# A change to a kernel

A Trainium2 kernel in raw Bass. Each change is traced through the code before it is run; then its result is given, and at the end why.

## The inputs

From the reference program:

~~~python
kernel_name = 'mk_hybrid_d1_jaxref_r4_32e7fc'
~~~

The reference program's inputs, by name, type and shape:

~~~text
L0_attn_a_x: float32 [4, 512, 512]
L0_attn_a_w_in: float32 [6144, 512]
L0_attn_a_w_out: float32 [512, 2048]
L0_attn_b_Wqa: float32 [512, 384]
L0_attn_b_Wqb: float32 [384, 2048]
L0_attn_b_Wkva: float32 [512, 192]
L0_attn_b_Wkvb: float32 [128, 3072]
L0_attn_b_Wo: float32 [2048, 512]
L0_ffn_gate_w: float32 [512, 8]
L0_ffn_w1: float32 [8, 512, 256]
L0_ffn_b1: float32 [8, 256]
L0_ffn_w2: float32 [8, 256, 512]
L0_ffn_b2: float32 [8, 512]
L0_ffn_shared_w1: float32 [512, 512]
L0_ffn_shared_b1: float32 [512]
L0_ffn_shared_w2: float32 [512, 512]
L0_ffn_shared_b2: float32 [512]
~~~

## The kernel

This version passes the check below. Parts that the changes do not touch are left out, as marked.

~~~python
from contextlib import ExitStack
import numpy as np
import concourse.bass as bass
from concourse import mybir
F32 = mybir.dt.float32
F32R = mybir.dt.float32r
ALU = mybir.AluOpType
ACT = mybir.ActivationFunctionType
AX = mybir.AxisListType
P = 128
D = 512
KD = D // P
B = 4
S = 512
NT = S // P
H = 16
DH = 128
HALF = 64
QUARTER = 32
KQ = 3
E = 8
NE = E + 2
HF = 256
KH = HF // P
SCALE = float(DH) ** -0.5
EPS = 1e-5
BIG = 1.0e30
FLT_MAX = 3.0e38
HI, LO = 0, 1
PT_AT = [0, 512, 1152, 1024]
PT_MOV = [(0, 0, 512), (512, 128, 384), (1152, 256, 256), (896, 256, 256)]
PT_ZERO = 896
PT_COLS = 1408
S_AT = [0, 128, 384, 768]
S_COLS = 1280
def product(nc, out, hi, lo, mov_hi, mov_lo, first, last):
    nc.tensor.matmul(out, hi, mov_hi, start=first, stop=False)
    nc.tensor.matmul(out, hi, mov_lo, start=False, stop=False)
    return nc.tensor.matmul(out, lo, mov_hi, start=False, stop=last)
def constants(nc, pool, m):
    nc.gpsimd.memset(m.ident[:, :], 0.0).then_inc(m.const_set, 1)
# ... lines 42 to 54 left out
CONSTS = 4 + E + 2 + 2
def norm_bank(m, r, t):
    return m.bank[(6 if r == 0 else 3) + t % 2]
def norm_stats_vector(nc, dve, m, n, r, b):
    c = B * r + b
    for t in range(NT):
        nc.vector.bn_stats(m.stats[:, b, t, :], m.x[:, b * NT + t, :]).then_inc(n.stats_done, 1)
    for t in range(NT):
        dve.wait_ge(n.stats_done, c * NT + t + 1)
        nc.vector.bn_aggr(m.moments[:, b, t, :], m.stats[:, b, t, :]).then_inc(n.moments_done, 1)
    dve.wait_ge(n.moments_done, NT * (c + 1))
    nc.vector.tensor_scalar_add(m.var[:, b, :], m.moments[:, b, :, 1], EPS).then_inc(n.var_done, 1)
    square, product_, factor = (m.newt[:, b, i, :] for i in range(3))
    dve.wait_ge(n.root_done, c + 1)
    nc.vector.reciprocal(m.rstd0[:, b, :], m.root[:, b, :]).then_inc(n.newton, 1)
    dve.wait_ge(n.newton, 5 * c + 1)
    nc.vector.tensor_tensor(square, m.rstd0[:, b, :], m.rstd0[:, b, :], ALU.mult).then_inc(n.newton, 1)
    dve.wait_ge(n.newton, 5 * c + 2)
    nc.vector.tensor_tensor(product_, square, m.var[:, b, :], ALU.mult).then_inc(n.newton, 1)
    dve.wait_ge(n.newton, 5 * c + 3)
    nc.vector.tensor_scalar(factor, product_, -0.5, 1.5, ALU.mult, ALU.add).then_inc(n.newton, 1)
    dve.wait_ge(n.newton, 5 * c + 4)
    nc.vector.tensor_tensor(m.rstd[:, b, :], m.rstd0[:, b, :], factor, ALU.mult).then_inc(n.newton, 1)
    dve.wait_ge(n.newton, 5 * c + 5)
def normalise(nc, dve, m, n, r, b, t):
    done = NT * (B * r + b) + t
    if done >= 2:
        dve.wait_ge(n.turned, done - 1)
    nc.vector.tensor_scalar(m.xn[:, t % 2, :], m.x[:, b * NT + t, :], m.moments[:, b, t, 0:1],
                            m.rstd[:, b, t:t + 1], ALU.subtract, ALU.mult).then_inc(n.normed, 1)
def norm_start_vector(nc, dve, m, n, r, b):
    normalise(nc, dve, m, n, r, b, 0)
    normalise(nc, dve, m, n, r, b, 1)
def norm_tile_vector(nc, dve, m, n, r, b, t):
    dve.wait_ge(n.xt_hi, NT * (B * r + b) + t + 1)
    at = (slice(None), b, slice(None), slice(t * P, t * P + P))
    nc.vector.tensor_tensor(m.xT[LO][at], norm_bank(m, r, t)[:, :].rearrange("p (k n) -> p k n", k=KD),
                            m.xT[HI][at].bitcast(F32), ALU.subtract).then_inc(n.xt_lo, 1)
    if t + 2 < NT:
        normalise(nc, dve, m, n, r, b, t + 2)
def norm_root_scalar(nc, act, m, n, r, b):
    act.wait_ge(n.var_done, B * r + b + 1)
    nc.scalar.activation(m.root[:, b, :], m.var[:, b, :], ACT.Sqrt).then_inc(n.root_done, 1)
def norm_tile_scalar(nc, act, m, n, r, b, t):
    act.wait_ge(n.turned, NT * (B * r + b) + t + 1)
    nc.scalar.activation(m.xT[HI][:, b, :, t * P:t * P + P],
                         norm_bank(m, r, t)[:, :].rearrange("p (k n) -> p k n", k=KD),
                         ACT.Copy).then_inc(n.xt_hi, 1)
def norm_tile_tensor(nc, pe, m, n, r, b, t):
    done = NT * (B * r + b) + t
    pe.wait_ge(n.normed, done + 1)
    if done >= 2:
        pe.wait_ge(n.xt_lo, done - 1)
    for k in range(KD):
        last = nc.tensor.transpose(norm_bank(m, r, t)[:, k * P:k * P + P],
                                   m.xn[:, t % 2, k * P:k * P + P], m.ident[:, :])
    last.then_inc(n.turned, 1)
OPEN = -1
def nothing(*_):
    pass
def scores_of(m, t):
    n = max(256, (t + 1) * P)
    return m.bank[max(t - 1, 0)][:, (256 if t == 1 else 0):(256 if t == 1 else 0) + n], n
def attend_tensor(nc, pe, m, a, mla, input_ready, first=nothing, after=nothing):
    parts = 3
    def keys(b):
        return (m.xT[HI][:, b, KQ, :], m.xT[LO][:, b, KQ, :]) if mla else (m.k[HI][:, :], m.k[LO][:, :])
    def scores(u, b):
        pe.wait_ge(a.q_lo, u + 1)
        pe.wait_ge(a.k_lo, u + 1)
        k_hi, k_lo = keys(b)
        for t in range(NT):
            out, n = scores_of(m, t)
            at = slice(t * P, t * P + P)
            product(nc, out, m.q[HI][:, at], m.q[LO][:, at], k_hi[:, 0:n], k_lo[:, 0:n],
                    True, True).then_inc(a.scores_done, 1)
    def turn(u):
        pe.wait_ge(a.probs_ready, NT * (u + 1))
        for group in ((0,), (1,), (3, 2)):
            col = 0
            for j in group:
                for t in range(j, NT):
                    last = nc.tensor.transpose(m.bank[min(j, 2)][:, col:col + P],
                                               m.s[:, S_AT[t] + j * P:S_AT[t] + j * P + P], m.ident[:, :])
                    col += P
            last.then_inc(a.pt_done, 1)
    def times_v(u):
        pe.wait_ge(a.v_lo, u + 1)
        for j in range(NT):
            if j < 3:
                pe.wait_ge(a.pt_lo, 3 * u + j + 1)
            src, q0, n = PT_MOV[j]
            at = slice(j * DH, j * DH + DH)
            last = product(nc, m.bank[5][:, q0:q0 + n], m.v[HI][:, at], m.v[LO][:, at],
                           m.pt_hi[:, src:src + n], m.pt_lo[:, src:src + n], j == 0, j == NT - 1)
        last.then_inc(a.av_done, 1)
    def output(v, slot, tiles):
        if tiles[0] == 0:
            pe.wait_ge(a.o_lo, v + 1)
        for t in tiles:
            ge(pe, a.y_added, NT * v + t - 1)
            at = slice(t * P, t * P + P)
            product(nc, m.bank[6 + t % 2][:, :], m.o[HI][:, at], m.o[LO][:, at],
                    m.wo[HI][:, slot, :], m.wo[LO][:, slot, :], True, True).then_inc(a.y_done, 1)
    def project_q(s, h, b):
# ... lines 160 to 166 left out
        else:
            ge(pe, a.vt_copied, s)
        kn = KQ if mla else KD
        for k in range(kn):
            at = slice(k * DH, k * DH + DH)
# ... lines 172 to 187 left out
    def project_v(s, h, b):
        if b == 0:
            pe.wait_ge(a.w_lo, parts * h + 3)
        pe.wait_ge(a.q_lo, s + 1)
        for k in range(KD):
            at = slice(1024 + k * DH, 1024 + k * DH + DH)
            last = product(nc, m.bank[3][:, :], m.w[HI][:, at], m.w[LO][:, at],
                           m.xT[HI][:, b, k, :], m.xT[LO][:, b, k, :], k == 0, k == KD - 1)
        last.then_inc(a.proj_done, 1)
    def combine(s, h):
        pe.wait_ge(a.w_lo, parts * h + 3)
        pe.wait_ge(a.nope_out, s + 1)
        pe.wait_ge(a.rope_out, s + 1)
        product(nc, m.bank[3][:, :], m.w[HI][:, 576:576 + DH], m.w[LO][:, 576:576 + DH],
                m.w[HI][:, 1024:1536], m.w[LO][:, 1024:1536], True, True).then_inc(a.combined, 1)
    def turn_v(s):
        pe.wait_ge(a.vt_copied, s + 1)
        pe.wait_ge(a.k_lo, s + 1)
        for t in range(NT):
            last = nc.tensor.transpose(m.bank[4][:, t * DH:t * DH + DH], m.vt[:, t * P:t * P + P], m.ident[:, :])
        last.then_inc(a.v_turned, 1)
    def step(h, b, n1, n2, new=True, hook=nothing):
        s = 4 * h + b
        u, v = s - 1, s - 2
        bu, slot = (b - 1) % B, (h if b >= 2 else h - 1) % 2
        if n1:
            scores(u, bu)
        if isinstance(h, int) and h == 0:
            input_ready(b)
        if new and mla:
            project_q(s, h, b)
        if n2:
            if b == 2:
                pe.wait_ge(a.wo_lo, h + 1)
            output(v, slot, (0, 1))
        if new and not mla:
            project_q(s, h, b)
        hook(b, 0)
        if n1:
            turn(u)
        if new:
            project_k(s, h, b)
            hook(b, 1)
            if not mla:
                project_v(s, h, b)
                hook(b, 2)
            elif b == 0:
                combine(s, h)
        if n2 and mla:
            output(v, slot, (2, 3))
        if n1:
            times_v(u)
        if n2 and not mla:
            output(v, slot, (2, 3))
        if new and not mla:
            turn_v(s)
        hook(b, 3)
# ... lines 245 to 252 left out
    step(H, 0, True, True, new=False)
    after(1)
    step(H, 1, False, True, new=False)
def attend_scalar(nc, act, m, a, mla, free, first=nothing, mid=nothing, after=nothing):
    parts = weight_parts(mla)
    proj = 2 if mla else 3
# ... lines 259 to 286 left out
    def exps(u, b):
        for t in range(NT):
            act.wait_ge(a.masked, NT * u + t + 1)
            at = m.s[:, S_AT[t]:S_AT[t] + (t + 1) * P]
            nc.scalar.activation(at, at, ACT.Exp, bias=m.top[:, b, t:t + 1], scale=-1.0,
                                 accum_out=m.rowsum[:, b, t:t + 1]).then_inc(a.probs_ready, 1)
    def probs_hi(u):
        for g, (dst, n, src) in enumerate(((0, 512, 0), (512, 384, 1), (1024, 384, 2))):
            act.wait_ge(a.pt_done, 3 * u + g + 1)
            nc.scalar.activation(m.pt_hi[:, dst:dst + n], m.bank[src][:, 0:n], ACT.Copy).then_inc(a.pt_hi, 1)
    def step(h, b, n1, new=True, mid=None, hook=nothing):
        s = 4 * h + b
        u, bu = s - 1, (b - 1) % B
# ... lines 300 to 322 left out
        if new:
            act.wait_ge(a.proj_done, proj * s + 2)
            if mla:
                nc.scalar.activation(m.xT[HI][0:HALF, b, KQ, :], m.bank[4][0:HALF, :], ACT.Copy).then_inc(a.k_hi, 1)
                if b == 0:
                    act.wait_ge(a.combined, h + 1)
# ... lines 329 to 365 left out
    step(H, 0, True, new=False, mid=lambda: mid(1))
    after(1)
def attend_vector(nc, dve, m, a, mla, first=nothing, mid=nothing, after=nothing):
    proj = 2 if mla else 3
    def mask_and_max(u, b):
        for t in range(NT):
            out, _ = scores_of(m, t)
            n = (t + 1) * P
            nc.vector.tensor_tensor_reduce(
                out=m.s[:, S_AT[t]:S_AT[t] + n], in0=out[:, 0:n], in1=m.mask[:, S - n:S], scale=-SCALE,
                scalar=FLT_MAX, op0=ALU.add, op1=ALU.min, accum_out=m.top[:, b, t:t + 1]).then_inc(a.masked, 1)
    def add_output(v, b, tiles):
        for t in tiles:
            dve.wait_ge(a.y_done, NT * v + t + 1)
            xt = m.x[:, b * NT + t, :]
            nc.vector.scalar_tensor_tensor(out=xt, in0=m.bank[6 + t % 2][:, :], scalar=m.inv[:, b, t:t + 1],
                                           in1=xt, op0=ALU.mult, op1=ALU.add).then_inc(a.y_added, 1)
    def probs_lo(u):
        for g, (dst, n, src) in enumerate(((0, 512, 0), (512, 384, 1), (1024, 384, 2))):
            dve.wait_ge(a.pt_hi, 3 * u + g + 1)
            nc.vector.tensor_tensor(m.pt_lo[:, dst:dst + n], m.bank[src][:, 0:n],
                                    m.pt_hi[:, dst:dst + n].bitcast(F32), ALU.subtract).then_inc(a.pt_lo, 1)
    def rest(out, bank, hi, done):
        return nc.vector.tensor_tensor(out, bank, hi.bitcast(F32), ALU.subtract).then_inc(done, 1)
    def step(h, b, n1, n2, new=True, mid=None, hook=nothing):
        s = 4 * h + b
        u, v, bu, bv = s - 1, s - 2, (b - 1) % B, (b - 2) % B
        if n1:
            dve.wait_ge(a.scores_done, NT * (u + 1))
        if n2:
            nc.vector.reciprocal(m.inv[:, bv, :], m.rowsum[:, bv, :]).then_inc(a.inverted, 1)
        if n1:
            mask_and_max(u, bu)
        if new and mla:
            dve.wait_ge(a.proj_done, proj * s + 1)
            ge(dve, a.rope_added, s)
            rotate(nc, m, m.bank[3]).then_inc(a.rope_out, 1)
        if n2:
            dve.wait_ge(a.inverted, v + 1)
            add_output(v, bv, (0, 1))
        if mid:
            mid()
        hook(b, OPEN)
        if new and not mla:
            dve.wait_ge(a.q_hi, s + 1)
            rest(m.q[LO][:, :], m.bank[3][:, :], m.q[HI][:, :], a.q_lo)
        hook(b, 0)
        if n1:
            probs_lo(u)
        if new:
            dve.wait_ge(a.k_hi, s + 1)
            if mla:
                rest(m.xT[LO][0:HALF, b, KQ, :], m.bank[4][0:HALF, :], m.xT[HI][0:HALF, b, KQ, :], a.k_lo)
                if b == 0:
                    dve.wait_ge(a.wo_hi, h + 1)
                    flat = m.bank[3][:, :].rearrange("p (a n) -> p a n", a=1)
                    rest(m.wo[LO][:, one(h % 2), :], flat, m.wo[HI][:, one(h % 2), :], a.wo_lo)
            else:
                rest(m.k[LO][:, :], m.bank[4][:, :], m.k[HI][:, :], a.k_lo)
            hook(b, 1)
            hook(b, 2)
        if n2:
            add_output(v, bv, (2, 3))
        if n1:
            dve.wait_ge(a.o_hi, u + 1)
            rest(m.o[LO][:, :], m.bank[5][:, :], m.o[HI][:, :], a.o_lo)
        if new and not mla:
            dve.wait_ge(a.v_hi, s + 1)
            rest(m.v[LO][:, :], m.bank[4][:, :], m.v[HI][:, :], a.v_lo)
        hook(b, 3)
# ... lines 436 to 440 left out
    for b in range(B):
        step(H - 1, b, True, True, mid=(lambda: mid(0)) if b == B - 1 else None)
    after(0)
    step(H, 0, True, True, new=False, mid=lambda: mid(1))
    after(1)
    step(H, 1, False, True, new=False)
def weight_parts(mla):
    if mla:
        return ((0, 384), (0, 384)), ((384, 576), (512, 704)), ((0, 512), (1024, 1536))
    return tuple(((512 * i, 512 * i + 512),) * 2 for i in range(3))
def attend_gpsimd(nc, pool, m, a, mla):
    def rest_w(h, part):
        pool.wait_ge(a.w_hi, 3 * h + part + 1)
        src, dst = weight_parts(mla)[part]
        at = slice(dst[0], dst[1])
        raw = m.wo_raw if mla and part == 2 else m.w_raw
        nc.gpsimd.tensor_tensor(m.w[LO][:, at], raw[:, src[0]:src[1]], m.w[HI][:, at].bitcast(F32),
                                ALU.subtract).then_inc(a.w_lo, 1)
    def rest_wo(h):
        pool.wait_ge(a.wo_hi, h + 1)
        at = one(h % 2)
        nc.gpsimd.tensor_tensor(m.wo[LO][:, at, :], m.wo_raw[:, 0:D].rearrange("p (a n) -> p a n", a=1),
                                m.wo[HI][:, at, :].bitcast(F32), ALU.subtract).then_inc(a.wo_lo, 1)
    def head(h):
        if not mla or isinstance(h, int) and h == 0:
            for part in range(3):
                rest_w(h, part)
        if not mla:
            rest_wo(h)
            return
        for b in range(B):
            s = 4 * h + b
            pool.wait_ge(a.rope_out, s + 1)
            ge(pool, a.q_lo, s)
            ge(pool, a.v_lo, s)
            if b == 0:
                pool.wait_ge(a.w_lo, 3 * (h + 1))
            nc.gpsimd.tensor_tensor(m.qf[HALF:P, :], m.ra[HALF:P, :], m.rb[HALF:P, :],
                                    ALU.add).then_inc(a.rope_added, 1)
            ahead = b == B - 1 and not last_head(h)
            if ahead:
                pool.wait_ge(a.rope_added, s + 1)
                rest_w(h + 1, 0)
            pool.wait_ge(a.q_hi, s + 1)
            nc.gpsimd.tensor_tensor(m.q[LO][:, :], m.qf[:, :], m.q[HI][:, :].bitcast(F32),
                                    ALU.subtract).then_inc(a.q_lo, 1)
            if ahead:
                rest_w(h + 1, 1)
                rest_w(h + 1, 2)
            pool.wait_ge(a.v_hi, s + 1)
            nc.gpsimd.tensor_tensor(m.v[LO][:, :], m.ctok[:, b, :], m.v[HI][:, :].bitcast(F32),
                                    ALU.subtract).then_inc(a.v_lo, 1)
    head(0)
    with pool.Fori(1, H - 1 if mla else H) as h:
        head(h)
    if mla:
        head(H - 1)
def load_head(sp, m, a, w_dram, wo_dram, h):
    sp.dma_start(m.w_raw[:, 0:w_dram.shape[2]], w_dram[one(h), :, :].rearrange("h p n -> p (h n)")).then_inc(a.w_loaded, 16)
    sp.dma_start(m.wo_raw[:, 0:D], wo_dram[one(h), :, :].rearrange("h p n -> p (h n)")).then_inc(a.wo_loaded, 16)
def attend_sync(nc, sp, m, a, mla, w_dram, wo_dram):
    with sp.Fori(1, H) as h:
        sp.wait_ge(a.w_lo, 3 * h)
        if not mla:
            sp.wait_ge(a.wo_lo, h)
        load_head(sp, m, a, w_dram, wo_dram, h)
def last_head(h):
    return isinstance(h, int) and h == H - 1
def one(i):
    return slice(i, i + 1) if isinstance(i, int) else bass.ds(i, 1)
def ge(eng, sem, value):
    if not isinstance(value, int) or value > 0:
        eng.wait_ge(sem, value)
def rotate(nc, m, bank):
    e, o = HALF, HALF + QUARTER
    nc.vector.tensor_tensor(m.ra[e:P, :], bank[e:P, :], m.rope[e:P, 0, :], ALU.mult)
    nc.vector.tensor_tensor(m.rb[e:o, :], bank[o:P, :], m.rope[o:P, 1, :], ALU.mult)
    return nc.vector.tensor_tensor(m.rb[o:P, :], bank[e:o, :], m.rope[e:o, 1, :], ALU.mult)
LATENT_BANK = [0, 1, 2, 5, 6]
def latent_tensor(nc, pe, m, l, input_ready, first):
    for b in range(B):
        input_ready(b)
        for c in range(KQ + 2):
            if b == 0 and c == 0:
                pe.wait_ge(l.w_lo, 1)
            if b == 0 and c == KQ:
                pe.wait_ge(l.w_lo, 2)
            if b:
                if c <= KQ:
                    pe.wait_ge(l.lo, (KQ + 1) * (b - 1) + c + 1)
                else:
                    pe.wait_ge(l.rope_out, b)
            for k in range(KD):
                at = slice(k * 384 + c * P, k * 384 + c * P + P) if c < KQ else \
                    slice(k * 192 + HALF * (c - KQ), k * 192 + HALF * (c - KQ) + P)
                w = m.w if c < KQ else m.wo1
                last = product(nc, m.bank[LATENT_BANK[c]][:, :], w[HI][:, at], w[LO][:, at],
                               m.xT[HI][:, b, k, :], m.xT[LO][:, b, k, :], k == 0, k == KD - 1)
            last.then_inc(l.done, 1)
            if c:
                first(b, c - 1)
        pe.wait_ge(l.ckv_out, b + 1)
        ge(pe, l.tok_out, b)
        for t in range(NT):
            last = nc.tensor.transpose(m.bank[7][:, t * P:t * P + P], m.ckv32[:, t * P:t * P + P], m.ident[:, :])
        last.then_inc(l.tok_done, 1)
    pe.wait_ge(l.lo, (KQ + 1) * B)
    pe.wait_ge(l.rope_lo, B)
def latent_scalar(nc, act, m, l, f, first):
    act.wait_ge(l.w_loaded, 16)
    act.wait_ge(f.up_done, KH * B * NE)
    nc.scalar.activation(m.w[HI][:, :], m.w_raw[:, :], ACT.Copy).then_inc(l.w_hi, 1)
    act.wait_ge(l.wkva_loaded, 16)
    act.wait_ge(f.y_done, NT * B * NE)
    nc.scalar.activation(m.wo1[HI][:, 0:768], m.wo_raw[:, 0:768], ACT.Copy).then_inc(l.w_hi, 1)
    for b in range(B):
        for i in range(OPEN, NT):
            first(b, i)
        act.wait_ge(l.done, (KQ + 2) * b + KQ + 1)
        nc.scalar.activation(m.ckv32[:, :], m.bank[5][:, :], ACT.Copy).then_inc(l.ckv_out, 1)
        act.wait_ge(l.done, (KQ + 2) * (b + 1))
        for c in range(KQ + 1):
            out = m.xT[HI][:, b, c, :] if c < KQ else m.ckv[HI][:, b, :]
            nc.scalar.activation(out, m.bank[LATENT_BANK[c]][:, :], ACT.Copy).then_inc(l.hi, 1)
        act.wait_ge(l.rope_added, b + 1)
        nc.scalar.activation(m.xT[HI][HALF:P, b, KQ, :], m.qf[HALF:P, :], ACT.Copy).then_inc(l.rope_hi, 1)
        act.wait_ge(l.tok_done, b + 1)
        nc.scalar.activation(m.ctok[:, b, :], m.bank[7][:, :], ACT.Copy).then_inc(l.tok_out, 1)
def latent_vector(nc, dve, m, l, first):
    for b in range(B):
        for i in range(OPEN, NT):
            first(b, i)
        dve.wait_ge(l.done, (KQ + 2) * (b + 1))
        ge(dve, l.rope_added, b)
        rotate(nc, m, m.bank[6]).then_inc(l.rope_out, 1)
        for c in range(KQ + 1):
            dve.wait_ge(l.hi, (KQ + 1) * b + c + 1)
            lo, hi = (m.xT[LO][:, b, c, :], m.xT[HI][:, b, c, :]) if c < KQ else (m.ckv[LO][:, b, :], m.ckv[HI][:, b, :])
            nc.vector.tensor_tensor(lo, m.bank[LATENT_BANK[c]][:, :], hi.bitcast(F32), ALU.subtract).then_inc(l.lo, 1)
def latent_gpsimd(nc, pool, m, l):
# ... lines 581 to 583 left out
    for b in range(B):
# ... lines 585 to 590 left out
        pool.wait_ge(l.rope_hi, b + 1)
        nc.gpsimd.tensor_tensor(m.xT[LO][HALF:P, b, KQ, :], m.qf[HALF:P, :],
                                m.xT[HI][HALF:P, b, KQ, :].bitcast(F32), ALU.subtract).then_inc(l.rope_lo, 1)
    pool.wait_ge(l.rope_lo, B)
CHAIN = 23
GAP = 14
GROUP = 32
BIAS_ROWS = 3 * GROUP
def gate_vector(nc, dve, m, g, b):
    count = [CHAIN * b]
    def then(op):
        count[0] += 1
        op.then_inc(g.chain, 1)
        dve.wait_ge(g.chain, count[0])
    def wide(x):
        return x[:, :].rearrange("p (n a) -> p n a", a=1).to_broadcast([P, NT, E])
    def first_of_largest(top, pick):
        then(nc.vector.tensor_reduce(top[:, :], m.logits[:, :, :], axis=AX.X, op=ALU.max))
        then(nc.vector.tensor_tensor(pick[:, :, :], m.logits[:, :, :], wide(top), ALU.is_equal))
        then(nc.vector.tensor_tensor(pick[:, :, :], pick[:, :, :], m.ramp[:, :, :], ALU.mult))
        then(nc.vector.tensor_reduce(m.rank[:, :], pick[:, :, :], axis=AX.X, op=ALU.max))
        then(nc.vector.tensor_tensor(pick[:, :, :], pick[:, :, :], wide(m.rank), ALU.is_equal))
# ... lines 613 to 636 left out
Y_BANK = [2, 5, 6, 7]
def expert_tensor(nc, pe, m, f, g, input_ready, first=nothing, after=nothing):
    def up(s, e, b, hook=nothing):
        if b == 0:
            pe.wait_ge(f.w1_lo, e + 1)
        for j in range(KH):
# ... lines 643 to 648 left out
            hook(j)
    def down(u, half, hook=nothing, biases=None):
        pe.wait_ge(f.h_lo, KH * (u + 1))
        if biases is not None:
# ... lines 653 to 674 left out
    def turn_logits(b):
        pe.wait_ge(g.lt_out, b + 1)
        ge(pe, g.gt_out, b)
        for t in range(NT):
            last = nc.tensor.transpose(m.bank[4][:, t * 2 * E:t * 2 * E + 2 * E], m.lt[:, t * P:t * P + P],
                                       m.ident[0:2 * E, 0:2 * E])
        last.then_inc(g.logits_done, 1)
    def turn_gates(b):
        pe.wait_ge(g.chain, CHAIN * (b + 1))
        for t in range(NT):
            last = nc.tensor.transpose(m.bank[4][0:BIAS_ROWS, t * P:t * P + P], m.packed[:, t, :].bitcast(F32),
                                       m.ident[:, :])
        last.then_inc(g.gt_done, 1)
    def step(e, b, biases=None):
        s = B * e + b
        up(s, e, b)
        if b == 1:
            pe.wait_ge(f.w2_lo, e + 1)
        down(s - 1, (b - 1) % 2, biases=biases)
    for b in range(B):
        input_ready(b)
        up(b, 0, b, hook=lambda j: first(b, j))
        if b:
            if b == 1:
                pe.wait_ge(f.w2_lo, 1)
            down(b - 1, (b - 1) % 2, hook=lambda t: first(b, 2 + t // 2) if t % 2 else None)
        else:
            first(b, 2)
            first(b, 3)
    for b in range(B):
        s = B + b
        logits(b)
        up(s, 1, b, hook=lambda j: None if j else turn_logits(b))
        if b == 1:
            pe.wait_ge(f.w2_lo, 2)
        down(s - 1, (b - 1) % 2, biases=b - 1 if b else None)
        turn_gates(b)
    for b in range(B):
        step(2, b, biases=None if b else B - 1)
    with pe.Fori(3, NE - 1) as e:
        for b in range(B):
            step(e, b)
    for b in range(B):
        step(NE - 1, b)
        if b >= 2:
            after(b - 2)
    down(B * NE - 1, 1)
def split_w1(nc, act, m, f, e):
    act.wait_ge(f.w1_loaded, 16 * e + 16)
    nc.scalar.activation(m.w[HI][:, 0:KD * HF], m.w_raw[:, 0:KD * HF], ACT.Copy).then_inc(f.w1_hi, 1)
    nc.scalar.activation(m.bias[:, :], m.b1[:, one(e), :], ACT.Copy).then_inc(f.bias_set, 1)
def expert_scalar(nc, act, m, f, g, a, first=nothing, mid=nothing, after=nothing):
    def step(e, b, n1, gates=False, hook=nothing):
        s = B * e + b
        hook(b, OPEN)
        if b == 0 and n1:
            act.wait_ge(f.up_done, KH * s)
            split_w1(nc, act, m, f, e)
        if gates:
            act.wait_ge(g.lt_done, b + 1)
            nc.scalar.activation(m.lt[:, :], m.bank[3][0:2 * E, :], ACT.Copy).then_inc(g.lt_out, 1)
        act.wait_ge(f.bias_set, e + 1)
        for j in range(KH):
            act.wait_ge(f.up_done, KH * s + j + 1)
            ge(act, f.h_lo, KH * s - KH + j + 1)
            nc.scalar.activation(m.hid[:, j, :], m.bank[j][:, :], ACT.Gelu,
                                 bias=m.bias[:, j:j + 1]).then_inc(f.gelu_done, 1)
            act.wait_ge(f.gelu_done, KH * s + j + 1)
            if j == 0 and not (isinstance(e, int) and s < 2):
                act.wait_ge(f.y_done, NT * (s - 1))
            nc.scalar.activation(m.h[HI][:, b % 2, j, :], m.hid[:, j, :], ACT.Copy).then_inc(f.h_hi, 1)
            hook(b, j)
        hook(b, 2)
        hook(b, 3)
        if gates:
            act.wait_ge(g.chain, CHAIN * b + GAP)
            nc.scalar.activation(m.gap_exp[:, :], m.gap[:, :], ACT.Exp).then_inc(g.exp_done, 1)
        if b == 0:
            act.wait_ge(f.w2_loaded, 16 * e + 16)
            if n1:
                act.wait_ge(f.y_done, NT * s)
            else:
                act.wait_ge(a.y_done, NT * B * H)
            nc.scalar.activation(m.wo[HI][:, :, :], m.wo_raw[:, :].rearrange("p (k n) -> p k n", k=KH), ACT.Copy).then_inc(f.w2_hi, 1)
        if gates:
            act.wait_ge(g.gt_done, b + 1)
            nc.scalar.activation(m.gt[:, :], m.bank[4][0:BIAS_ROWS, :], ACT.Copy).then_inc(g.gt_out, 1)
    for b in range(B):
        step(0, b, False, hook=first)
    for b in range(B):
        step(1, b, True, gates=True)
    with act.Fori(2, NE - 1) as e:
        for b in range(B):
            step(e, b, True)
    for b in range(B):
        step(NE - 1, b, True)
        if b >= 2:
            mid(b - 2)
            after(b - 2)
def expert_vector(nc, dve, m, f, g, first=nothing, mid=nothing, after=nothing):
    def add(u, b, e, tiles=range(NT)):
        for t in tiles:
            dve.wait_ge(f.y_done, NT * u + t + 1)
            xt = m.x[:, b * NT + t, :]
            nc.vector.scalar_tensor_tensor(out=xt, in0=m.bank[Y_BANK[t]][:, :], scalar=m.gates[:, b * NT + t, one(e)],
                                           in1=xt, op0=ALU.mult, op1=ALU.add).then_inc(f.y_added, 1)
    def step(e, b, n1, gates=False, hook=nothing):
        s = B * e + b
        hook(b, OPEN)
        for j in range(KH):
            dve.wait_ge(f.h_hi, KH * s + j + 1)
            nc.vector.tensor_tensor(m.h[LO][:, b % 2, j, :], m.hid[:, j, :], m.h[HI][:, b % 2, j, :].bitcast(F32),
                                    ALU.subtract).then_inc(f.h_lo, 1)
            hook(b, j)
        if gates:
            gate_vector(nc, dve, m, g, b)
        if n1:
            add(s - 1, (b - 1) % B, e if b else e - 1, (0, 1))
        hook(b, 2)
        if n1:
            add(s - 1, (b - 1) % B, e if b else e - 1, (2, 3))
        hook(b, 3)
    for b in range(B):
        step(0, b, b >= 1, hook=first)
    for b in range(B):
        step(1, b, True, gates=True)
    with dve.Fori(2, NE - 1) as e:
        for b in range(B):
            step(e, b, True)
    for b in range(B):
        step(NE - 1, b, True)
        if b >= 2:
            mid(b - 2)
            after(b - 2)
    add(B * NE - 1, B - 1, NE - 1)
def expert_gpsimd(nc, pool, m, f):
    def expert(e):
        n = KD * HF
        pool.wait_ge(f.w1_hi, e + 1)
        nc.gpsimd.tensor_tensor(m.w[LO][:, 0:n], m.w_raw[:, 0:n], m.w[HI][:, 0:n].bitcast(F32),
                                ALU.subtract).then_inc(f.w1_lo, 1)
        pool.wait_ge(f.w2_hi, e + 1)
        nc.gpsimd.tensor_tensor(m.wo[LO][:, :, :], m.wo_raw[:, :].rearrange("p (k n) -> p k n", k=KH),
                                m.wo[HI][:, :, :].bitcast(F32), ALU.subtract).then_inc(f.w2_lo, 1)
    expert(0)
    with pool.Fori(1, NE) as e:
        expert(e)
def expert_sync(nc, sp, m, f, a, w1, w2):
    def expert(e, first):
        if first:
            sp.wait_ge(a.w_lo, 3 * H)
            sp.wait_ge(a.wo_lo, H)
        else:
            sp.wait_ge(f.w1_lo, e)
        sp.dma_start(m.w_raw[:, 0:KD * HF], w1[one(e), :, :].rearrange("e p n -> p (e n)")).then_inc(f.w1_loaded, 16)
        if not first:
            sp.wait_ge(f.w2_lo, e)
        sp.dma_start(m.wo_raw[:, :], w2[one(e), :, :].rearrange("e p n -> p (e n)")).then_inc(f.w2_loaded, 16)
    expert(0, True)
    with sp.Fori(1, NE) as e:
        expert(e, False)
class NormSems:
    def __init__(self, sem):
# ... lines 838 to 846 left out
class AttendSems:
    def __init__(self, sem, mla):
# ... lines 849 to 871 left out
        self.y_done = sem("y_done")
        self.y_added = sem("y_added")
        self.projections = 2 if mla else 3
        if mla:
# ... lines 876 to 899 left out
    def __init__(self, sem):
        self.lt_done = sem("lt_done")
        self.lt_out = sem("lt_out")
        self.logits_done = sem("logits_done")
        self.chain = sem("chain")
        self.exp_done = sem("exp_done")
        self.gt_done = sem("gt_done")
        self.gt_out = sem("gt_out")
# ... lines 908 to 921 left out
        self.y_added = sem("y_added")
class Buffers:
    pass
def program(nc, x_in, wa, woa, wqa, wkva, wb, wob, rope, gate, w1, b1, w2, b2, out):
    with ExitStack() as ctx:
        def sb(name, shape, dt=F32):
            return ctx.enter_context(nc.sbuf_tensor(name, shape, dt))
        def pair(name, shape):
            return [sb(name + "_hi", shape, F32R), sb(name + "_lo", shape, F32R)]
        def named(prefix):
            return lambda name: ctx.enter_context(nc.semaphore(f"{prefix}_{name}"))
# ... lines 933 to 955 left out
        m.inv = sb("inv", [P, B, NT])
        m.stats = sb("stats", [P, B, NT, 6])
        m.moments = sb("moments", [P, B, NT, 2])
        m.var, m.root, m.rstd0, m.rstd = (sb(n, [P, B, NT]) for n in ("var", "root", "rstd0", "rstd"))
        m.newt = sb("newt", [P, B, 3, NT])
        m.ckv = pair("ckv", [P, B, S])
# ... lines 962 to 967 left out
        m.gw = sb("gw", [P, KD, 2 * E], F32R)
        m.b1 = sb("b1", [P, NE, KH])
        m.bias = sb("bias", [P, KH])
        m.b2 = sb("b2", [BIAS_ROWS, D], F32R)
# ... lines 972 to 974 left out
        m.packed = sb("packed", [P, NT, BIAS_ROWS], F32R)
        m.gates = sb("gates", [P, B * NT, NE])
        m.ramp, m.logits, m.pick1, m.pick2 = (sb(n, [P, NT, E]) for n in ("ramp", "logits", "pick1", "pick2"))
        m.top1, m.top2, m.rank, m.gap, m.gap_exp = (sb(n, [P, NT]) for n in ("top1", "top2", "rank", "gap", "gap_exp"))
        m.bank = [ctx.enter_context(nc.psum_tensor(f"bank{i}", [P, 512], F32)) for i in range(8)]
        m.const_set = ctx.enter_context(nc.semaphore("const_set"))
        x_loaded = [ctx.enter_context(nc.semaphore(f"x_loaded{b}")) for b in range(B)]
        small_loaded, m.gw_split, m.b2_split, stored = (
            ctx.enter_context(nc.semaphore(n)) for n in ("small_loaded", "gw_split", "b2_split", "stored"))
        SMALL = 16 * 5
        n = NormSems(named("norm"))
        a1, a2 = AttendSems(named("attn"), False), AttendSems(named("mla"), True)
        lat = LatentSems(named("latent"))
        g = [GateSems(named(f"gate{i}")) for i in range(2)]
        f = [ExpertSems(named(f"expert{i}")) for i in range(2)]
        A_END, F_END = NT * B * H, NT * B * NE
        block = ctx.enter_context(nc.Block())
        @block.sync
        def _(sp):
            def load_x(b):
                sp.dma_start(m.x[:, b * NT:(b + 1) * NT, :],
                             x_in[b, :, :].rearrange("(t p) d -> p t d", p=P)).then_inc(x_loaded[b], 16)
            load_x(0)
            load_head(sp, m, a1, wa, woa, 0)
            for b in range(1, B):
                load_x(b)
            sp.dma_start(m.gw_raw[:, :, :], gate).then_inc(small_loaded, 16)
            sp.dma_start(m.b1[:, :, :], b1).then_inc(small_loaded, 16)
            sp.dma_start(m.b2_raw, b2).then_inc(small_loaded, 16)
            sp.dma_start(m.rope[HALF:P, 0, :], rope[0, :, :]).then_inc(small_loaded, 16)
            sp.dma_start(m.rope[HALF:P, 1, :], rope[1, :, :]).then_inc(small_loaded, 16)
            attend_sync(nc, sp, m, a1, False, wa, woa)
            expert_sync(nc, sp, m, f[0], a1, w1, w2)
            sp.wait_ge(f[0].w1_lo, NE)
            sp.dma_start(m.w_raw[:, :], wqa).then_inc(lat.w_loaded, 16)
            sp.wait_ge(f[0].w2_lo, NE)
            sp.dma_start(m.wo_raw[:, 0:768], wkva).then_inc(lat.wkva_loaded, 16)
            sp.wait_ge(lat.w_lo, 2)
            load_head(sp, m, a2, wb, wob, 0)
            attend_sync(nc, sp, m, a2, True, wb, wob)
            expert_sync(nc, sp, m, f[1], a2, w1, w2)
            for b in range(B):
                sp.wait_ge(f[1].y_added, F_END - NT * (B - 1 - b))
                sp.dma_start(out[b, :, :].rearrange("(t p) d -> p t d", p=P),
                             m.x[:, b * NT:(b + 1) * NT, :]).then_inc(stored, 16)
            sp.wait_ge(stored, 16 * B)
        @block.gpsimd
        def _(pool):
            constants(nc, pool, m)
            attend_gpsimd(nc, pool, m, a1, False)
            pool.wait_ge(m.gw_split, 1)
            nc.gpsimd.tensor_tensor(m.gw[:, :, E:2 * E], m.gw_raw[:, :, :], m.gw[:, :, 0:E].bitcast(F32),
                                    ALU.subtract).then_inc(m.gw_split, 1)
            expert_gpsimd(nc, pool, m, f[0])
            latent_gpsimd(nc, pool, m, lat)
            attend_gpsimd(nc, pool, m, a2, True)
            pool.wait_ge(a2.q_lo, B * H)
            expert_gpsimd(nc, pool, m, f[1])
        def woven(r, start, tile):
            def first(b, i):
                if r == 0 and b == 1:
                    if i in (OPEN, 2):
                        start(2 if i == OPEN else 3)
                    if i >= 0:
                        for t in (0, 1):
                            tile(2 + i // 2, 2 * (i % 2) + t)
                elif b == 0 or (r and b == 1):
                    later = b + 1 if r == 0 else b + 2
                    if i == OPEN:
                        start(later)
                    else:
                        tile(later, i)
            return first
        @block.scalar
        def _(act):
            def root(r):
                return lambda b: norm_root_scalar(nc, act, m, n, r, b)
            def tile(r):
                return lambda b, t: norm_tile_scalar(nc, act, m, n, r, b, t)
            def tiles(r):
                return lambda b: [tile(r)(b, t) for t in range(NT)]
            def behind_attention(r, a, e):
                def after(i):
                    if i == 0:
                        act.wait_ge(a.proj_done, a.projections * B * H)
                        split_w1(nc, act, m, e, 0)
                    tiles(r)(i)
                return after
            root(0)(0)
            tiles(0)(0)
            attend_scalar(nc, act, m, a1, False, nothing, woven(0, root(0), tile(0)), root(1), behind_attention(1, a1, f[0]))
            act.wait_ge(small_loaded, SMALL)
            nc.scalar.activation(m.gw[:, :, 0:E], m.gw_raw[:, :, :], ACT.Copy).then_inc(m.gw_split, 1)
            nc.scalar.activation(m.b2[:, :], m.b2_raw, ACT.Copy).then_inc(m.b2_split, 1)
            expert_scalar(nc, act, m, f[0], g[0], a1, woven(1, root(1), tile(1)), root(2), tiles(2))
            latent_scalar(nc, act, m, lat, f[0], woven(2, root(2), tile(2)))
            attend_scalar(nc, act, m, a2, True, lambda i: act.wait_ge(lat.done, (KQ + 2) * B), nothing, root(3),
                          behind_attention(3, a2, f[1]))
            expert_scalar(nc, act, m, f[1], g[1], a2, woven(3, root(3), tile(3)))
        @block.vector
        def _(dve):
            def stats(r):
                return lambda b: norm_stats_vector(nc, dve, m, n, r, b)
            def tile(r):
                return lambda b, t: norm_tile_vector(nc, dve, m, n, r, b, t)
            def start(r):
                def opened(b):
                    if r == 0:
                        dve.wait_ge(x_loaded[b], 16)
                    stats(r)(b)
                    norm_start_vector(nc, dve, m, n, r, b)
                return opened
            def tiles(r):
                def after(b):
                    norm_start_vector(nc, dve, m, n, r, b)
                    for t in range(NT):
                        tile(r)(b, t)
                return after
            dve.wait_ge(x_loaded[0], 16)
            stats(0)(0)
            tiles(0)(0)
            dve.wait_ge(m.const_set, CONSTS)
            attend_vector(nc, dve, m, a1, False, woven(0, start(0), tile(0)), stats(1), tiles(1))
            dve.wait_ge(m.b2_split, 1)
            second = slice(GROUP, GROUP + E + 1)
            nc.vector.tensor_tensor(m.b2[second, :], m.b2_raw[second, :], m.b2[second, :].bitcast(F32),
                                    ALU.subtract).then_inc(m.b2_split, 1)
            expert_vector(nc, dve, m, f[0], g[0], woven(1, start(1), tile(1)), stats(2), tiles(2))
            latent_vector(nc, dve, m, lat, woven(2, start(2), tile(2)))
            dve.wait_ge(small_loaded, SMALL)
            attend_vector(nc, dve, m, a2, True, nothing, stats(3), tiles(3))
            expert_vector(nc, dve, m, f[1], g[1], woven(3, start(3), tile(3)))
        @block.tensor
        def _(pe):
            def tile(r):
                return lambda b, t: norm_tile_tensor(nc, pe, m, n, r, b, t)
            def ready(r):
                return lambda b: pe.wait_ge(n.xt_lo, NT * (B * r + b + 1))
            def ready_and_banks(b):
                ready(0)(b if b < 2 else B - 1)
            def behind(r, bank_free):
                def after(i):
                    if i == 0:
                        bank_free()
                    for t in range(NT):
                        tile(r)(i, t)
                return after
            def a1_banks():
                pe.wait_ge(a1.vt_copied, B * H)
                pe.wait_ge(a1.v_lo, B * H)
            def a2_banks():
                pe.wait_ge(a2.nope_out, B * H)
                pe.wait_ge(a2.rope_out, B * H)
                pe.wait_ge(a2.k_lo, B * H)
            pe.wait_ge(m.const_set, CONSTS)
            for t in range(NT):
                tile(0)(0, t)
            attend_tensor(nc, pe, m, a1, False, ready_and_banks, woven(0, nothing, tile(0)), behind(1, a1_banks))
            expert_tensor(nc, pe, m, f[0], g[0], ready(1), woven(1, nothing, tile(1)),
                          behind(2, lambda: pe.wait_ge(g[0].gt_out, B)))
            latent_tensor(nc, pe, m, lat, ready(2), woven(2, nothing, tile(2)))
            attend_tensor(nc, pe, m, a2, True, nothing, nothing, behind(3, a2_banks))
            expert_tensor(nc, pe, m, f[1], g[1], ready(3), woven(3, nothing, tile(3)))
def kernel(**inputs):
    import concourse.bacc as bacc
    from concourse.bass_utils import run_bass_kernel_spmd
    def arr(name):
        return np.asarray(inputs[name])
    def tiles(w, cols):
        return w.reshape(-1, P, cols).transpose(1, 0, 2)
    c = np.ascontiguousarray
    w_in = arr("L0_attn_a_w_in").reshape(H, 3, DH, KD, P).transpose(0, 4, 1, 3, 2).reshape(H, P, 3 * KD * DH)
    wo_a = arr("L0_attn_a_w_out").T.reshape(H, DH, D)
    turned = np.concatenate([np.arange(0, HALF, 2), np.arange(1, HALF, 2)])
    order = np.concatenate([np.arange(HALF), HALF + turned])
    wqb = arr("L0_attn_b_Wqb").reshape(KQ, P, H, DH)[:, :, :, order].transpose(2, 1, 0, 3).reshape(H, P, KQ * DH)
    wkvb = arr("L0_attn_b_Wkvb").reshape(P, H, HALF + DH)
    wb = np.concatenate([wqb, wkvb[:, :, :HALF].transpose(1, 0, 2), wkvb[:, :, HALF:].transpose(1, 2, 0)], axis=2)
    wkva = arr("L0_attn_b_Wkva")[:, np.concatenate([np.arange(P), P + turned])]
    wob = arr("L0_attn_b_Wo").reshape(H, DH, D)
    sw1, sb1, sw2 = arr("L0_ffn_shared_w1"), arr("L0_ffn_shared_b1"), arr("L0_ffn_shared_w2")
    w1 = np.concatenate([sw1.reshape(D, 2, HF).transpose(1, 0, 2), arr("L0_ffn_w1")])
    w1 = w1.reshape(NE, KD, P, HF).transpose(0, 2, 1, 3).reshape(NE, P, KD * HF)
    b1 = np.concatenate([sb1.reshape(2, HF), arr("L0_ffn_b1")]).reshape(NE, KH, P).transpose(2, 0, 1)
    w2 = np.concatenate([sw2.reshape(2, HF, D), arr("L0_ffn_w2")])
    w2 = w2.reshape(NE, KH, P, D).transpose(0, 2, 1, 3).reshape(NE, P, KH * D)
    b2 = np.concatenate([arr("L0_ffn_shared_b2")[None], arr("L0_ffn_b2")])
    b2 = np.tile(np.concatenate([b2, np.zeros((GROUP - E - 1, D), np.float32)]), (3, 1))
    inv_freq = (1.0 / np.float32(10000.0) ** (np.arange(QUARTER, dtype=np.float32) * np.float32(2.0 / HALF))).astype(np.float32)
    freqs = inv_freq[:, None] * np.arange(S, dtype=np.float32)[None, :]
    rope = np.stack([np.concatenate([np.cos(freqs), np.cos(freqs)]), np.concatenate([np.sin(freqs), -np.sin(freqs)])]).astype(np.float32)
    arrays = {
        "x_in": c(arr("L0_attn_a_x")), "wa": c(w_in), "woa": c(wo_a),
        "wqa": c(tiles(arr("L0_attn_b_Wqa"), 384).reshape(P, -1)), "wkva": c(tiles(wkva, 192).reshape(P, -1)),
        "wb": c(wb), "wob": c(wob), "rope": c(rope), "gate": c(tiles(arr("L0_ffn_gate_w"), E)),
        "w1": c(w1), "b1": c(b1), "w2": c(w2), "b2": c(b2),
    }
    nc = bacc.Bacc("TRN2", target_bir_lowering=False, num_devices=1)
    args = [nc.dram_tensor("dram_" + k, v.shape, mybir.dt.from_np(v.dtype), kind="ExternalInput").ap() for k, v in arrays.items()]
    args.append(nc.dram_tensor("dram_out", (B, S, D), F32, kind="ExternalOutput").ap())
    program(nc, *args)
    r = run_bass_kernel_spmd(nc, [{"dram_" + k: v for k, v in arrays.items()}], core_ids=[0])
    return r.results[0]["dram_out"]
~~~

## The check

Each version is built for the chip and then run in the instruction-level simulator with its race detector on. The run must end, and the outputs must be finite and agree with the reference within bounds. A version can fail by a data race, a semaphore race, a deadlock, NaN or inf, wrong values, a read of memory that it has not written, or a refusal by the build. The simulator fills memory that was never written with NaN and refuses most reads of bytes that still belong to an earlier tile.

## Change 1, to the kernel above

~~~diff
--- before.py
+++ after.py
@@ -86,12 +86,12 @@
     normalise(nc, dve, m, n, r, b, 0)
     normalise(nc, dve, m, n, r, b, 1)
 def norm_tile_vector(nc, dve, m, n, r, b, t):
+    if t + 2 < NT:
+        normalise(nc, dve, m, n, r, b, t + 2)
     dve.wait_ge(n.xt_hi, NT * (B * r + b) + t + 1)
     at = (slice(None), b, slice(None), slice(t * P, t * P + P))
     nc.vector.tensor_tensor(m.xT[LO][at], norm_bank(m, r, t)[:, :].rearrange("p (k n) -> p k n", k=KD),
                             m.xT[HI][at].bitcast(F32), ALU.subtract).then_inc(n.xt_lo, 1)
-    if t + 2 < NT:
-        normalise(nc, dve, m, n, r, b, t + 2)
 def norm_root_scalar(nc, act, m, n, r, b):
     act.wait_ge(n.var_done, B * r + b + 1)
     nc.scalar.activation(m.root[:, b, :], m.var[:, b, :], ACT.Sqrt).then_inc(n.root_done, 1)
@@ -767,9 +767,8 @@
         for b in range(B):
             step(e, b, True)
     for b in range(B):
-        step(NE - 1, b, True)
+        step(NE - 1, b, True, hook=lambda b, i: mid(b - 2) if b >= 2 and i == OPEN else None)
         if b >= 2:
-            mid(b - 2)
             after(b - 2)
 def expert_vector(nc, dve, m, f, g, first=nothing, mid=nothing, after=nothing):
     def add(u, b, e, tiles=range(NT)):
@@ -801,10 +800,13 @@
     with dve.Fori(2, NE - 1) as e:
         for b in range(B):
             step(e, b, True)
-    for b in range(B):
-        step(NE - 1, b, True)
+    def last_hook(b, i):
+        if b >= 2 and i == OPEN:
+            dve.wait_ge(f.y_added, NT * (B * (NE - 1) + b - 1))
+            mid(b - 2)
+    for b in range(B):
+        step(NE - 1, b, True, hook=last_hook)
         if b >= 2:
-            mid(b - 2)
             after(b - 2)
     add(B * NE - 1, B - 1, NE - 1)
 def expert_gpsimd(nc, pool, m, f):
@@ -1030,20 +1032,32 @@
             attend_gpsimd(nc, pool, m, a2, True)
             pool.wait_ge(a2.q_lo, B * H)
             expert_gpsimd(nc, pool, m, f[1])
-        def woven(r, start, tile):
+        places = {(1, i): (0, i) for i in range(NT)}
+        places.update({(2, t): (1, t // 2) for t in range(NT)})
+        places.update({(3, t): (1, 2 + t // 2) for t in range(NT)})
+        later = dict(zip([(2, t) for t in range(NT)] + [(3, t) for t in range(NT)],
+                         [(0, 3), (1, 0), (1, 1), (1, 2), (1, 3), (2, 0), (2, 1), (2, 2)]))
+        def woven(r, stats, start, tile):
             def first(b, i):
-                if r == 0 and b == 1:
-                    if i in (OPEN, 2):
-                        start(2 if i == OPEN else 3)
-                    if i >= 0:
-                        for t in (0, 1):
-                            tile(2 + i // 2, 2 * (i % 2) + t)
-                elif b == 0 or (r and b == 1):
-                    later = b + 1 if r == 0 else b + 2
-                    if i == OPEN:
-                        start(later)
-                    else:
-                        tile(later, i)
+                if r == 0:
+                    if b == 0 and i == OPEN:
+                        stats(1)
+                        start(1)
+                    if b == 1 and i == OPEN:
+                        stats(2)
+                        start(2)
+                    if b == 1 and i == 2:
+                        stats(3)
+                        start(3)
+                elif i == OPEN and b < 2:
+                    stats(b + 2)
+                    if b == 0:
+                        start(2)
+                for (batch, t), place in (later if r else places).items():
+                    if place == (b, i):
+                        tile(batch, t)
+                        if r and (batch, t) == (2, NT - 1):
+                            start(3)
             return first
         @block.scalar
         def _(act):
@@ -1062,48 +1076,50 @@
                 return after
             root(0)(0)
             tiles(0)(0)
-            attend_scalar(nc, act, m, a1, False, nothing, woven(0, root(0), tile(0)), root(1), behind_attention(1, a1, f[0]))
+            attend_scalar(nc, act, m, a1, False, nothing, woven(0, root(0), nothing, tile(0)), root(1), behind_attention(1, a1, f[0]))
             act.wait_ge(small_loaded, SMALL)
             nc.scalar.activation(m.gw[:, :, 0:E], m.gw_raw[:, :, :], ACT.Copy).then_inc(m.gw_split, 1)
             nc.scalar.activation(m.b2[:, :], m.b2_raw, ACT.Copy).then_inc(m.b2_split, 1)
-            expert_scalar(nc, act, m, f[0], g[0], a1, woven(1, root(1), tile(1)), root(2), tiles(2))
-            latent_scalar(nc, act, m, lat, f[0], woven(2, root(2), tile(2)))
+            expert_scalar(nc, act, m, f[0], g[0], a1, woven(1, root(1), nothing, tile(1)), root(2), tiles(2))
+            latent_scalar(nc, act, m, lat, f[0], woven(2, root(2), nothing, tile(2)))
             attend_scalar(nc, act, m, a2, True, lambda i: act.wait_ge(lat.done, (KQ + 2) * B), nothing, root(3),
                           behind_attention(3, a2, f[1]))
-            expert_scalar(nc, act, m, f[1], g[1], a2, woven(3, root(3), tile(3)))
+            expert_scalar(nc, act, m, f[1], g[1], a2, woven(3, root(3), nothing, tile(3)))
         @block.vector
         def _(dve):
             def stats(r):
-                return lambda b: norm_stats_vector(nc, dve, m, n, r, b)
+                def measured(b):
+                    if r == 0:
+                        dve.wait_ge(x_loaded[b], 16)
+                    norm_stats_vector(nc, dve, m, n, r, b)
+                return measured
+            def start(r):
+                return lambda b: norm_start_vector(nc, dve, m, n, r, b)
+            def both(r):
+                def begun(b):
+                    stats(r)(b)
+                    start(r)(b)
+                return begun
             def tile(r):
                 return lambda b, t: norm_tile_vector(nc, dve, m, n, r, b, t)
-            def start(r):
-                def opened(b):
-                    if r == 0:
-                        dve.wait_ge(x_loaded[b], 16)
-                    stats(r)(b)
-                    norm_start_vector(nc, dve, m, n, r, b)
-                return opened
             def tiles(r):
                 def after(b):
-                    norm_start_vector(nc, dve, m, n, r, b)
                     for t in range(NT):
                         tile(r)(b, t)
                 return after
-            dve.wait_ge(x_loaded[0], 16)
-            stats(0)(0)
+            both(0)(0)
             tiles(0)(0)
             dve.wait_ge(m.const_set, CONSTS)
-            attend_vector(nc, dve, m, a1, False, woven(0, start(0), tile(0)), stats(1), tiles(1))
+            attend_vector(nc, dve, m, a1, False, woven(0, stats(0), start(0), tile(0)), both(1), tiles(1))
             dve.wait_ge(m.b2_split, 1)
             second = slice(GROUP, GROUP + E + 1)
             nc.vector.tensor_tensor(m.b2[second, :], m.b2_raw[second, :], m.b2[second, :].bitcast(F32),
                                     ALU.subtract).then_inc(m.b2_split, 1)
-            expert_vector(nc, dve, m, f[0], g[0], woven(1, start(1), tile(1)), stats(2), tiles(2))
-            latent_vector(nc, dve, m, lat, woven(2, start(2), tile(2)))
+            expert_vector(nc, dve, m, f[0], g[0], woven(1, stats(1), start(1), tile(1)), both(2), tiles(2))
+            latent_vector(nc, dve, m, lat, woven(2, stats(2), start(2), tile(2)))
             dve.wait_ge(small_loaded, SMALL)
-            attend_vector(nc, dve, m, a2, True, nothing, stats(3), tiles(3))
-            expert_vector(nc, dve, m, f[1], g[1], woven(3, start(3), tile(3)))
+            attend_vector(nc, dve, m, a2, True, nothing, both(3), tiles(3))
+            expert_vector(nc, dve, m, f[1], g[1], woven(3, stats(3), start(3), tile(3)))
         @block.tensor
         def _(pe):
             def tile(r):
@@ -1129,12 +1145,12 @@
             pe.wait_ge(m.const_set, CONSTS)
             for t in range(NT):
                 tile(0)(0, t)
-            attend_tensor(nc, pe, m, a1, False, ready_and_banks, woven(0, nothing, tile(0)), behind(1, a1_banks))
-            expert_tensor(nc, pe, m, f[0], g[0], ready(1), woven(1, nothing, tile(1)),
+            attend_tensor(nc, pe, m, a1, False, ready_and_banks, woven(0, nothing, nothing, tile(0)), behind(1, a1_banks))
+            expert_tensor(nc, pe, m, f[0], g[0], ready(1), woven(1, nothing, nothing, tile(1)),
                           behind(2, lambda: pe.wait_ge(g[0].gt_out, B)))
-            latent_tensor(nc, pe, m, lat, ready(2), woven(2, nothing, tile(2)))
+            latent_tensor(nc, pe, m, lat, ready(2), woven(2, nothing, nothing, tile(2)))
             attend_tensor(nc, pe, m, a2, True, nothing, nothing, behind(3, a2_banks))
-            expert_tensor(nc, pe, m, f[1], g[1], ready(3), woven(3, nothing, tile(3)))
+            expert_tensor(nc, pe, m, f[1], g[1], ready(3), woven(3, nothing, nothing, tile(3)))
 def kernel(**inputs):
     import concourse.bacc as bacc
     from concourse.bass_utils import run_bass_kernel_spmd
~~~

### Trace

1. Hunks in order.
 - `norm_tile_vector`: `normalise(t + 2)` moves ahead of the `n.xt_hi` wait; touches `m.xn[t % 2]`, `n.turned`, `n.normed`.
 - `expert_scalar`: `mid(b - 2)` moves from after the last expert's step to its OPEN hook (`n.root_done`).
 - `expert_vector`: the same move, behind a new wait on `f.y_added`.
 - `woven`: gains `stats`; tables `places` (r = 0) and `later` (r >= 1) place the tiles.
 - Scalar and tensor callers: new argument lists.
 - Vector callers: `stats`, `start`, `both`; `tiles` no longer starts the norm, `mid` does.

2. Does the earlier `normalise` overwrite `xn` too soon or block? For tile t with number done, it normalises done+2 and waits `n.turned >= done + 1`, which means tile done has been transposed out of the same slot. The following `xt_hi` wait already depended on that turn. PE's turn of tile done needs `n.xt_lo >= done - 1`, that is tile done-2, subtracted one call earlier. Example: round 0, batch 0, t=0: wait turned >= 1, write slot 0, then wait xt_hi >= 1. PE reached tile 0 with normed >= 1 from the start. No cycle.

3. `tiles(r)` lost `norm_start_vector`; is every batch started exactly once?
 - Round 0: `both(0)(0)`, then `start(1)` at (0,OPEN), `start(2)` at (1,OPEN), `start(3)` at (1,2), as before. The x_loaded wait now sits in `stats`.
 - Rounds 1 to 3: batches 0 and 1 by `both(r)` as mid, batch 2 at (0,OPEN), batch 3 after tile (2,3).
 Each start contributes two `normed` and tiles t=0,1 contribute two: four per batch, in increasing order.

4. Attention mid. `both(1)(0)` runs in step(H-1, 3). Tile 16 waits turned >= 15 and tile 17 waits turned >= 16; all 16 round-0 tiles were turned in head 0. Is x[0] final? Its last adds are at step(H-1, 2), v = 4(H-1). Yes. `both(1)(1)` runs in step(H, 0), after `after(0)`. It waits turned >= 19 and 20, while Vector has already waited xt_hi >= 20 in `tiles(1)(0)`, so the count is there. x[1] got its last adds in step(H-1, 3). Slot overwrites are covered by the same waits. Round 3 has tiles 48 and 49 waiting 47 and 48, all turned in round 2.

5. Last expert mid. At b=2 Vector waits y_added >= 4*(36+1) = 148. Step(9,1) added u=36, batch 0, taking the count to 148, so x[0] is final and landed. The Trainium skill warns, on the Vector page, that the pipeline drain does not make a same-engine read after write safe; this wait supplies the order before `bn_stats`. At b=3 the value is 152, with u=37 added in step(9,2). Neither value needs a later add, so the wait cannot block on itself.

6. Does the root handshake close there? Scalar finishes step(9,1), then at OPEN of step(9,2) waits `var_done` for c=8. Vector needs only step(9,1)'s h_hi and y_done to arrive; the latter come from PE's down in its step(9,1). Then Vector waits root_done >= 9. At b=3 both engines come from `after(0)`, where PE turns tiles after its step(9,2). PE's step(9,2) needs h_lo for u=37 and earlier adds, all issued before. Starts for tiles 32, 33 and 36, 37 wait 31, 32, 35, 36; all met. With f[1], mid is `nothing` and the added waits are harmless. Bodies of up and down are partly left out, but their order relative to these hooks is printed.

7. Do all engines visit the `later` places in one order? Places: (0,3), (1,0..3), (2,0..2). expert_tensor calls hook j=0,1 in up, then 2 and 3 in down for b >= 1, and 2, 3 directly for b=0. Scalar and Vector step(0,b) call OPEN, 0, 1, 2, 3. latent_tensor calls c-1 = 0..3; its scalar and vector partners loop OPEN..3. Batch 2's last tile is at (1,2), before PE's `input_ready(2)`; batch 3's is at (2,2), before `input_ready(3)`. All 8 tiles are met once.

8. First-trip waits in the expert round, r=1. (0,3): tile 24 was normalised at start(2). It writes normed for 26 on Vector. (1,0): PE tile 25 has normed 26; Vector adds normalise 27. (1,2): tile 27; then `start(3)` normalises 28, waiting turned >= 27, and 29, waiting turned >= 28; Vector has waited xt_hi >= 28. (1,3): PE tile 28 waits normed >= 29. (2,0): tile 29, Vector normalises 31 after turned >= 30. (2,1): tile 30, normalised at (1,3). (2,2): PE tile 31 waits normed 32 and xt_lo >= 30, both from Vector's (2,0).
 Can Vector reach (2,0)? It needs h_hi for s=2, j=0; Scalar needs y_done >= 4, from PE's down(0) at b=1. PE does not need (2,0)'s Vector work until (2,1) or later. Closed.

9. Is stats(3) at (1,OPEN), and normalise of batch 3 up to (2,0), still reading an unmodified x[3]? In expert 0 Vector adds u=0 in step(0,1), u=1 in step(0,2), u=2 in step(0,3). x[3] changes in step(1,0). x[2] is last normalised at (1,0), and changed in step(0,3). Both reads precede the change.

10. Latent round. Scalar and Vector run all first(b,·) before waiting `l.done`. At b=0 both wait for tile (2,0), which PE turns after c=4; PE's b=0 waits only on w_lo, fed by Scalar's earlier splits. At b=1, PE's c waits need l.lo up to 4 and rope_out 1, from Vector's finished b=0. At b=2 tiles (3,1..3) follow c=1,2,3, whose l.lo waits of 6, 7, 8 come from Vector's b=1. Scalar's b=1 work (ckv_out 2, tok_out) follows tile (3,0), which PE issues before waiting on it. The in-place write of xT batch b does not meet batch 3. Norm banks 3 and 4 are outside LATENT_BANK and bank 7. Parts of latent_gpsimd are left out; nothing there moved.

11. Counters c: stats run (r,0), (r,1), (r,2), (r,3), and Scalar's roots follow the same order, so `5 * c` newton values match. Names: `later` is now only the outer dict, not assigned inside `first`; `nothing(*_)` takes the arguments. `last_hook` closes over its own b parameter.

12. Weighing: the riskiest new access is the early `bn_stats` and `normalise` of x[0] in the last expert; `dve.wait_ge(f.y_added, NT * (B * (NE - 1) + b - 1))` closes it. The next riskiest, tile 31 at (2,2), is closed by normed and xt_lo from (2,0). No fault was found; the forecast is a pass, with residual risk in unseen hook and `after(0)` placement in attention.

Verdict before the run: it passes the check (chance of passing: 91 in 100).

### Result

The version failed with a data race.

~~~text
PsumBankConflict: PSUM bank conflict (core 0): PE WRITE(bank2) and the earlier DVE READ(bank2) both use PSUM bank 2, partitions 0-31, and nothing orders them: the earlier instruction is DVE instruction #1830 and engine PE is only synchronized with DVE instructions through #1827.
Prior Instruction I-3579 : DVE TensorScalarPtr wait:S[expert0_y_done]>=157 out=[dt.float32@x_set+6144:[[8192, 128], [1, 512]]] in=[dt.float32@bank2_set:[[512, 128], [1, 512]], dt.float32@gates_set+129:[[160, 128], [1, 1]], dt.float32@x_set+6144:[[8192, 128], [1, 512]]] op0=AluOpType.mult reverse0=False op1=AluOpType.add reverse1=False apply_transpose=False is_tensor_scalar_addr=False is_scalar_tensor_tensor=True is_tensor_tensor_scan=False negate_second_output=False  update:S[expert0_y_added]++1
Current Instruction I-7846 :  PE Matmult out=[dt.float32@bank2_set:[[512, 128], [1, 512]]] in=[dt.float32r@xT_hi_set:[[8192, 128], [1, 512]], dt.float32r@w_hi_set+256:[[1536, 128], [1, 128]]] start_tensor_calc=True stop_tensor_calc=False tile_size=(128, 128) tile_position=(0, 0) 
~~~

## Trying a fix

Earlier instruction: `expert0_y_done` >= 157 = 4*39+1 is `add` of u=39, t=0, reading `Y_BANK[0]` = 2. Current: `w_hi`+256 and `xT_hi`+0 mean `latent_tensor` b=0, c=2, k=0, writing `LATENT_BANK[2]` = 2. Before the change PE ran tile (2,0) at (0,0), after c=1; its `n.normed` wait needed Vector work behind the final `add`. The change moves that tile to (0,3), after c=4. `input_ready(0)` waits only for `n.xt_lo` 36, reached in `after(0)`. Banks 5 (c=3) and 6 (c=4) lose their order too; bank 7 is still written after (0,3). PE needs all four adds: `f[0].y_added` >= `F_END` = 160. One wait before `latent_tensor` covers them and leaves the placement alone. In the expert rounds (0,3) still precedes `down(0)`.

~~~diff
--- before.py
+++ after.py
@@ -1149,4 +1149,5 @@
             expert_tensor(nc, pe, m, f[0], g[0], ready(1), woven(1, nothing, nothing, tile(1)),
                           behind(2, lambda: pe.wait_ge(g[0].gt_out, B)))
+            pe.wait_ge(f[0].y_added, F_END)
             latent_tensor(nc, pe, m, lat, ready(2), woven(2, nothing, nothing, tile(2)))
             attend_tensor(nc, pe, m, a2, True, nothing, nothing, behind(3, a2_banks))
~~~

The 160th `y_added` is the last of the final `add`, so banks 2, 5, 6 and 7 have been read before any latent matmul. The final adds need only `y_done` from PE's `down(B * NE - 1, 1)`, issued before the wait, and the tiles of `after(1)`, also issued before it, so no cycle arises. The remaining risk is a second race that this first one hid, likely resting on waits in left-out lines; a pass is expected. Chance of passing: 88 in 100.

The patched version passed the check.

The run confirms that the missing order was the fault and that the checker found no other; the patched version was not run on a chip. The patch cures the fault, with more order than needed: c=0 and c=1 write banks 0 and 1, which the final adds never read, and now wait for those adds as well. That gives up their possible overlap. A wait just before c=2 would cover banks 2, 5 and 6 and keep it. The try's sentence that PE needs all four adds is too strict: bank 7 is still ordered by the `n.normed` wait at (0,3), so the three adds that read banks 2, 5 and 6, a count of 159, are enough.

## Why change 1 failed

The message and the Trainium skill's PSUM page decide the case: a TensorE write and a VectorE read of one bank and quadrant at once raise an error and can return wrong data. An early write would also replace y. The `n.normed` wait of tile (2,0), placed before c=2, protected banks 2, 5 and 6; `l.w_lo` did not stand for the adds. The opening lines of `latent_gpsimd`, which lead to `l.w_lo`, are left out, but the message shows that at c=2 nothing orders PE behind the add that reads bank 2. A chip is exposed to harm (not run).

The trace in hindsight. Step 10 went wrong. It noted that "PE's b=0 waits only on w_lo", which leaves out the `n.xt_lo` wait of `input_ready(0)`, the `n.normed` and `n.xt_lo` waits of tile (2,0) and the `l.ckv_out` wait, and closed the banks with "Norm banks 3 and 4 are outside LATENT_BANK and bank 7". It compared the latent banks with the norm banks only, and never with `Y_BANK = [2, 5, 6, 7]`, whose last readers are the tail adds.

It also placed tile (2,0) after c=4 without asking what its former place had ordered: `pe.wait_ge(n.normed, done + 1)` was the hidden barrier. Reading `expert_vector`'s last line beside `LATENT_BANK = [0, 1, 2, 5, 6]` would have shown it. `l.w_lo` traced back through `latent_scalar` reaches `f.up_done` and `f.y_done`, not `f.y_added`, which the patched version waits for.

Step 2 has a smaller slip: PE's turn of tile number done needs the subtraction of done-2, which is two calls earlier, not one. Its finding of no cycle still holds. Step 4 says that all 16 round-0 tiles were turned in head 0, but PE turns the four of batch 0 before `attend_tensor`; its waits are met all the same. Step 12 ranked risks in x and in norm tile 31, and none in the PSUM banks that pass from the expert phase to the latent phase.

To carry over. When interleaved work moves later on an engine's queue, list the waits it carried and check every access between its old and new places, to PSUM or SBUF, against the earlier accesses by other engines that those waits ordered. A wait on `y_done` shows that the bank was filled; that it was read takes `y_added`, or a later Vector increment that is ordered after the add, as `n.normed` was here.
